# Prologue of the first batch pair reworked (direct fp32 key projection, part of the query replication moved from DMA to GpSimd) and the row-sum reciprocals moved to a later step

A Trainium2 kernel in raw Bass, reviewed for correctness before it was run.

## The reference

~~~python
import numpy as np
import jax
import jax.numpy as jnp
def _softmax(x, axis=-1):
    return jax.nn.softmax(x, axis=axis)
def _gelu(x):
    return jax.nn.gelu(x, approximate=True)
def _silu(x):
    return jax.nn.silu(x)
def _sigmoid(x):
    return jax.nn.sigmoid(x)
def _layernorm(x, axis=-1, eps=1e-05):
    m = jnp.mean(x, axis=axis, keepdims=True)
    v = jnp.var(x, axis=axis, keepdims=True)
    return (x - m) / jnp.sqrt(v + eps)
def _scatter_add(tgt, idx, src, axis=0):
    return tgt.at[idx].add(src)
def _segment_sum(src, seg, n):
    return jax.ops.segment_sum(src, seg, n)
kernel_name = 'mk_seq_preln_d1_jaxref_r8_322291'
def setup_inputs(seed: int=0):
    np.random.seed(seed)
    _w = jnp.asarray
    def _L0_attn_setup():
        import jax, jax.numpy as jnp
        import numpy as np
        D_MODEL = 128
        NUM_HEADS = 16
        D_K = D_MODEL // NUM_HEADS
        MAX_LEN = 128
        BATCH = 8
        SEQ = 128
        key = jax.random.key(seed)
        ks = jax.random.split(key, 12)
        s = 0.02
        inp = {'x': jax.random.normal(ks[0], (BATCH, SEQ, D_MODEL), dtype=jnp.float32), 'Wq': jax.random.normal(ks[1], (D_MODEL, D_MODEL), dtype=jnp.float32) * s, 'bq': jnp.zeros((D_MODEL,), dtype=jnp.float32), 'Wk': jax.random.normal(ks[2], (D_MODEL, D_MODEL), dtype=jnp.float32) * s, 'bk': jnp.zeros((D_MODEL,), dtype=jnp.float32), 'Wv': jax.random.normal(ks[3], (D_MODEL, D_MODEL), dtype=jnp.float32) * s, 'bv': jnp.zeros((D_MODEL,), dtype=jnp.float32), 'Wo': jax.random.normal(ks[4], (D_MODEL, D_MODEL), dtype=jnp.float32) * s, 'bo': jnp.zeros((D_MODEL,), dtype=jnp.float32), 'relative_k': jax.random.normal(ks[5], (2 * MAX_LEN - 1, D_K), dtype=jnp.float32), 'relative_v': jax.random.normal(ks[6], (2 * MAX_LEN - 1, D_K), dtype=jnp.float32)}
        return inp
    _L0_attn_in = _L0_attn_setup()
    def _L0_ffn_setup():
        import jax, jax.numpy as jnp
        import numpy as np
        TOP_K = 2
        def gelu(x):
            return jax.nn.gelu(x, approximate=False)
        key = jax.random.key(seed)
        ks = jax.random.split(key, 6)
        B, L, D, H, E, S = (4, 256, 128, 256, 8, 2)
        sd = 0.02
        return {'x': jax.random.normal(ks[0], (B, L, D), dtype=jnp.float32), 'router_w': jax.random.normal(ks[1], (D, E), dtype=jnp.float32) * sd, 'router_b': jnp.zeros((E,), dtype=jnp.float32), 'w1': jax.random.normal(ks[2], (E, D, H), dtype=jnp.float32) * sd, 'b1': jnp.zeros((E, H), dtype=jnp.float32), 'w2': jax.random.normal(ks[3], (E, H, D), dtype=jnp.float32) * sd, 'b2': jnp.zeros((E, D), dtype=jnp.float32), 'sw1': jax.random.normal(ks[4], (S, D, H), dtype=jnp.float32) * sd, 'sb1': jnp.zeros((S, H), dtype=jnp.float32), 'sw2': jax.random.normal(ks[5], (S, H, D), dtype=jnp.float32) * sd, 'sb2': jnp.zeros((S, D), dtype=jnp.float32)}
    _L0_ffn_in = _L0_ffn_setup()
    _d = {'L0_attn_x': _L0_attn_in['x'], 'L0_attn_Wq': _L0_attn_in['Wq'], 'L0_attn_bq': _L0_attn_in['bq'], 'L0_attn_Wk': _L0_attn_in['Wk'], 'L0_attn_bk': _L0_attn_in['bk'], 'L0_attn_Wv': _L0_attn_in['Wv'], 'L0_attn_bv': _L0_attn_in['bv'], 'L0_attn_Wo': _L0_attn_in['Wo'], 'L0_attn_bo': _L0_attn_in['bo'], 'L0_attn_relative_k': _L0_attn_in['relative_k'], 'L0_attn_relative_v': _L0_attn_in['relative_v'], 'L0_ffn_router_w': _L0_ffn_in['router_w'], 'L0_ffn_router_b': _L0_ffn_in['router_b'], 'L0_ffn_w1': _L0_ffn_in['w1'], 'L0_ffn_b1': _L0_ffn_in['b1'], 'L0_ffn_w2': _L0_ffn_in['w2'], 'L0_ffn_b2': _L0_ffn_in['b2'], 'L0_ffn_sw1': _L0_ffn_in['sw1'], 'L0_ffn_sb1': _L0_ffn_in['sb1'], 'L0_ffn_sw2': _L0_ffn_in['sw2'], 'L0_ffn_sb2': _L0_ffn_in['sb2']}
    _x0 = _d['L0_attn_x']
    _d['L0_attn_x'] = jax.random.normal(jax.random.fold_in(jax.random.key(seed), 1), (16, 512, 128), dtype=_x0.dtype)
    del _x0
    return _d
def reference(L0_attn_x, L0_attn_Wq, L0_attn_bq, L0_attn_Wk, L0_attn_bk, L0_attn_Wv, L0_attn_bv, L0_attn_Wo, L0_attn_bo, L0_attn_relative_k, L0_attn_relative_v, L0_ffn_router_w, L0_ffn_router_b, L0_ffn_w1, L0_ffn_b1, L0_ffn_w2, L0_ffn_b2, L0_ffn_sw1, L0_ffn_sb1, L0_ffn_sw2, L0_ffn_sb2):
    def _L0_attn_ref(x, Wq, bq, Wk, bk, Wv, bv, Wo, bo, relative_k, relative_v):
        import jax, jax.numpy as jnp
        import numpy as np
        D_MODEL = 128
        NUM_HEADS = 16
        D_K = D_MODEL // NUM_HEADS
        MAX_LEN = 128
        BATCH = 8
        SEQ = 128
        B, L, D = x.shape
        H, dk = (NUM_HEADS, D_K)
        Q = (x @ Wq.T + bq).reshape(B, L, H, dk).transpose(0, 2, 1, 3)
        K = (x @ Wk.T + bk).reshape(B, L, H, dk).transpose(0, 2, 1, 3)
        V = (x @ Wv.T + bv).reshape(B, L, H, dk).transpose(0, 2, 1, 3)
        rel_pos = jnp.arange(L)[None, :] - jnp.arange(L)[:, None] + (MAX_LEN - 1)
        rel_k = relative_k[rel_pos]
        rel_v = relative_v[rel_pos]
        scale = 1.0 / np.sqrt(dk).astype(np.float32)
        scores = jnp.einsum('bhld,bhrd->bhlr', Q, K) * scale
        scores = scores + jnp.einsum('bhld,lrd->bhlr', Q, rel_k)
        attn = jax.nn.softmax(scores, axis=-1)
        out = jnp.einsum('bhlr,bhrd->bhld', attn, V)
        out = out + jnp.einsum('bhlr,lrd->bhld', attn, rel_v)
        out = out.transpose(0, 2, 1, 3).reshape(B, L, D)
        return out @ Wo.T + bo
    def _L0_ffn_ref(x, router_w, router_b, w1, b1, w2, b2, sw1, sb1, sw2, sb2):
        import jax, jax.numpy as jnp
        import numpy as np
        TOP_K = 2
        def gelu(x):
            return jax.nn.gelu(x, approximate=False)
        B, L, D = x.shape
        E = router_b.shape[0]
        S = sw1.shape[0]
        xf = x.reshape(-1, D)
        sh = gelu(jnp.einsum('nd,sdh->snh', xf, sw1) + sb1[:, None, :])
        shared_out = (jnp.einsum('snh,shd->nd', sh, sw2) + sb2.sum(0)) / S
        gates = xf @ router_w + router_b
        topv, topi = jax.lax.top_k(gates, TOP_K)
        probs = jax.nn.softmax(topv, axis=-1)
        comb = jnp.einsum('nke,nk->ne', jax.nn.one_hot(topi, E, dtype=xf.dtype), probs)
        h = gelu(jnp.einsum('nd,edh->enh', xf, w1) + b1[:, None, :])
        y = jnp.einsum('enh,ehd->end', h, w2) + b2[:, None, :]
        moe_out = jnp.einsum('ne,end->nd', comb, y)
        return (shared_out + moe_out).reshape(B, L, D)
    x = L0_attn_x
    x = x + _L0_attn_ref(_layernorm(x, axis=-1), L0_attn_Wq, L0_attn_bq, L0_attn_Wk, L0_attn_bk, L0_attn_Wv, L0_attn_bv, L0_attn_Wo, L0_attn_bo, L0_attn_relative_k, L0_attn_relative_v)
    x = x + _L0_ffn_ref(_layernorm(x, axis=-1), L0_ffn_router_w, L0_ffn_router_b, L0_ffn_w1, L0_ffn_b1, L0_ffn_w2, L0_ffn_b2, L0_ffn_sw1, L0_ffn_sb1, L0_ffn_sw2, L0_ffn_sb2)
    return x
_drawn_inputs = setup_inputs
def setup_inputs(seed=0):
    import zlib
    import numpy as np
    out = dict(_drawn_inputs(seed))
    spreads = {'L0_attn_bq': (0.0, 0.703),
     'L0_attn_bk': (0.0, 0.8),
     'L0_attn_bv': (0.0, 0.358),
     'L0_attn_bo': (0.0, 0.1),
     'L0_ffn_router_b': (0.0, 0.1),
     'L0_ffn_b1': (0.0, 0.688),
     'L0_ffn_b2': (0.0, 0.1),
     'L0_ffn_sb1': (0.0, 0.689),
     'L0_ffn_sb2': (0.0, 0.1)}
    factors = {'L0_attn_Wk': 8.0, 'L0_attn_Wv': 8.0}
    for name, (base, spread) in spreads.items():
        noise = np.random.default_rng([zlib.crc32(name.encode()), seed]).standard_normal(out[name].shape)
        drawn = base * np.exp(spread * noise) if base else spread * noise
        out[name] = jnp.asarray(drawn.astype(out[name].dtype))
    for name, factor in factors.items():
        out[name] = (out[name] * factor).astype(out[name].dtype)
    return out
~~~

## The kernel before

This version passed the check below.

Parts that the change does not touch are left out, as marked.

~~~python
import math
from contextlib import ExitStack
import numpy as np
import concourse.bass as bass
from concourse import mybir
F32 = mybir.dt.float32
F16 = mybir.dt.float16
U32 = mybir.dt.uint32
U8 = mybir.dt.uint8
ALU = mybir.AluOpType
ACT = mybir.ActivationFunctionType
AX_X = mybir.AxisListType.X
P = 128
B, L, D = 16, 512, 128
H, DK = 16, 8
MAX_LEN = 128
NE, NS, HID = 8, 2, 256
EXPERTS = NS + NE
LN_EPS = 1e-5
SCALE = float(np.float32(1.0) / np.sqrt(DK).astype(np.float32))
PAIRS = B // 2
TOK = 2 * L
QT = 4
QUADS = 8
ROWS = QT * QUADS
STEPS = L // ROWS
TWOS = STEPS // 2
RT = L // P
TILES = STEPS * QUADS
REL_K = 3 * QT * DK
RK_COLS = 2 * L - QT
RV_COLS = (L - ROWS) + L
NT = B * L // P
TPB = L // P
DUOS = QUADS // 2
ROUNDS = 2
IN_ROUND = QUADS // ROUNDS
TR_BANKS = (0, 4, 5, 6)
PIECE_BANK = 1
AV_BANK = 7
GROUPS = L // P
GROUP_STEPS = P // ROWS
FAR = 2
FAR_COLS = (RT - FAR) * P
KEYS = L + FAR_COLS
START = 1
W_SCALE = 64.0
INV_SCALE = 1024.0
LOOK = 3
SLOTS = 4
M4, M16, IOTA, M8 = 0, 4, 20, 28
IDENT = 36
CONSTS = IDENT + P
AHEAD = {(8, 0): "rows0", (8, 1): "rows1", (9, 0): "keys0", (9, 1): "keys1", (11, 1): "queries0", (12, 0): "natural0",
         (12, 1): "queries1", (13, 0): "natural1", (13, 1): "relative00", (14, 0): "relative01", (14, 1): "relative10",
         (15, 0): "relative11"}
CHUNKS = 2 * EXPERTS
IN_PAIR = 5
# ... lines 59 to 61 left out
OWN = {(0, 1): "values0", (1, 0): "values1"}
FIRST_LOADS = {1: (0, 0), 2: (0, 1), 3: (0, 2), 11: (1, 0), 12: (1, 1), 13: (1, 2)}
FIRST = {(7, 0): "sums", (7, 1): "spread", (8, 0): "output", (12, 1): "hidden", (13, 1): "gates"}
# ... lines 65 to 70 left out
def attention_ffn(nc, x, w_qkv, cols, rows, wo_t, bo, rk_win, rv_win, rw, rb, w1, w2, b2,
                  sw1, sw2, sb2, b1_cols, consts, rel_scratch, out):
    with ExitStack() as ctx:
        def sb(name, shape, dt=F32):
            return ctx.enter_context(nc.sbuf_tensor(name, shape, dt))
        def sem(name):
            return ctx.enter_context(nc.semaphore(name))
        ps = ctx.enter_context(nc.psum_tensor("ps", [P, 8, 512], F32))
# ... lines 79 to 100 left out
        b1_s = sb("b1_s", [P, EXPERTS, 2])
        b2_s = sb("b2_s", [EXPERTS, D])
        half_pow = sb("half_pow", [P, 8])
        e_const = sb("e_const", [P, TPB])
        settled, settled_rows = sb("settled", [P, 1]), sb("settled_rows", [P, 4])
        stats = sb("stats", [P, 8, 6])
        mv = sb("mv", [P, 8, 2])
        var_eps = sb("var_eps", [P, 8])
        rstd = sb("rstd", [P, 8])
        xn_t = sb("xn_t", [P, TOK])
        xn_split = xn_t[:].bitcast(F16).rearrange("p (a c) -> p a c", a=2)
        q_hi = sb("q_hi", [P, TOK], F16)
        k_lo = sb("k_lo", [P, 2, KEYS], F16)
        q_twice = sb("q_twice", [P, 2, TOK], F16)
        q_f = sb("q_f", [P, TOK])
        keys = [sb(f"keys{i}", [P, 8 * KEYS], F16) for i in range(2)]
        k_both = [a[:, 0:4 * KEYS].rearrange("p (h b c) -> p h b c", h=2, b=2) for a in keys]
        k_hi = [a[:, 4 * KEYS:6 * KEYS].rearrange("p (b c) -> p b c", b=2) for a in keys]
        k_swap = [a[:, 6 * KEYS:8 * KEYS].rearrange("p (b c) -> p b c", b=2) for a in keys]
# ... lines 120 to 126 left out
        stat_lo = [sb(f"stat_lo{i}", [P, 2, QUADS, ROWS], F16) for i in range(2)]
        stat_rel = [sb(f"stat_rel{i}", [REL_K, QUADS, 4, QT, DK], F16) for i in range(2)]
        rv_step = sb("rv_step", [P, RT, ROWS * DK])
        neg_max = sb("neg_max", [P, QUADS])
        row_sum = [sb(f"row_sum{i}", [P, STEPS * QUADS]) for i in range(2)]
        inv_all = sb("inv_all", [P, 2, PAIRS * STEPS * QUADS], F16)
        head_rows, head_scaled = sb("head_rows", [P, 2, H]), sb("head_scaled", [P, 2, H])
        probs = sb("probs", [P, QUADS, L])
        probs_t = [sb(f"probs_t{i}", [P, QUADS, RT, P]) for i in range(2)]
        first_k = attn_t[:, TOK:2 * TOK].rearrange("p (b c) -> p b c", b=2)
        w1_s = attn_t[:, 3 * TOK:3 * TOK + EXPERTS * HID].rearrange("p (e h) -> p e h", e=EXPERTS)
        w2_s = attn_t[:, 3 * TOK + EXPERTS * HID:3 * TOK + 2 * EXPERTS * HID].rearrange("p (e k d) -> p e k d", e=EXPERTS, k=2)
        rk3 = probs[0:REL_K, 5:7, :].rearrange("p a c -> p (a c)")[:, 0:RK_COLS]
        v_masked = sb("v_masked", [P, 2 * ROWS, 4])
        r_masked = sb("r_masked", [P, 8, QT, DK])
        rel_o = sb("rel_o", [P, 4, 32])
        rel_t = sb("rel_t", [P, 2, P])
        spread_other = sb("spread_other", [P, QT * D], F16)
        spread_rows = [a[:, 0:QT * D].rearrange("p (l h d) -> p l h d", l=QT, h=H) for a in (q_hi, spread_other)]
# ... lines 146 to 168 left out
        b2_split = sb("b2_split", [3 * 32, D], F16)
        split = keys[0][:, 8 * L:12 * L].rearrange("p (a s c) -> p a s c", a=2, s=2)
        h_hi, h_lo = split[:, 0], split[:, 1]
        halves = probs_t[0][:].rearrange("p q r c -> p (q r c)").bitcast(F16).rearrange("p (a s k c) -> p a s k c", a=2, s=SLOTS, k=2)
        hid_h, hid_l = halves[:, 0], halves[:, 1]
        hid = probs[:].rearrange("p (e k) c -> p e k c", e=SLOTS)
        loaded, w1_loaded, w2_loaded, ffn_loaded = sem("loaded"), sem("w1_loaded"), sem("w2_loaded"), sem("ffn_loaded")
        w_high, w_low, ffn_setup = sem("w_high"), sem("w_low"), sem("ffn_setup")
        qkv_high, qkv_low, xn_low = sem("qkv_high"), sem("qkv_low"), sem("xn_low")
        setup_dve = sem("setup_dve")
        setup_pool = sem("setup_pool")
        x_landed, q_copies_landed, k_copies_landed = sem("x_landed"), sem("q_copies_landed"), sem("k_copies_landed")
        first_q_landed, first_k_landed, rk_high = sem("first_q_landed"), sem("first_k_landed"), sem("rk_high")
        x_batch_landed = sem("x_batch_landed")
        var_ready, rstd_ready, xn_ready, xn_tr = sem("var_ready"), sem("rstd_ready"), sem("xn_ready"), sem("xn_tr")
        xn_t_ready, proj_done, hi_ready = sem("xn_t_ready"), sem("proj_done"), sem("hi_ready")
        q_ready, k_ready, nat_ready = sem("q_ready"), sem("k_ready"), sem("nat_ready")
        nat_tr, q_split_low, v_ready = sem("nat_tr"), sem("q_split_low"), sem("v_ready")
        dve_link, ln_link, inv_link = sem("dve_link"), sem("ln_link"), sem("inv_link")
# ... lines 188 to 206 left out
        LOADS = 5
        FFN_LOADS = 7
        SETUP_FIRST, SETUP_DVE = 5, 8
        SETUP_POOL = 10
        POOL_LINKS = 10
        STAT_OPS = 4
        COPIES = 6
        KEY_COPIES = 12
# ... lines 215 to 234 left out
        def _(sp):
# ... lines 236 to 274 left out
                sp.dma_start(rv_step[:], blocks[:, :, 0:ROWS * DK]).then_inc(rv_landed, 16)
            def store_rel(pair, row, s):
                if s % 2 == 0:
                    return
                twos = s // 2
                sp.wait_ge(rel_t_ready, START + pair * TWOS + twos + 1)
                for a in range(4):
                    cols = slice((4 * twos + a) * P, (4 * twos + a + 1) * P)
                    sp.dma_start(rel_scratch[bass.ds(row, 32), cols], rel_t[32 * a:32 * a + 32, twos % 2, :]).then_inc(rel_stored[twos % 2], 16)
            def first_queries(cols, landed):
                def part(rows):
                    return rows.rearrange("p (b c) -> p b c", b=2)[:, :, cols]
                sp.wait_ge(hi_ready, START + 2)
                for half in range(2):
                    for copy in range(2):
                        sp.dma_start(part(q_twice[64 * copy:64 * copy + 64, half, :]), part(q_hi[64 * half:64 * half + 64, :])).then_inc(landed, 16)
                sp.wait_ge(q_low_ready, START + 2)
                for half in range(2):
                    sp.dma_start(part(q_lo_pair[64 - 64 * half:128 - 64 * half, 1, :]), part(q_lo[64 * half:64 * half + 64, :])).then_inc(landed, 16)
            def copy_queries(pair):
                sp.wait_ge(stat_ready, START + pair * STEPS * STAT_OPS)
                sp.wait_ge(hi_ready, START + pair * 4 + 4)
                for half in range(2):
                    for copy in range(2):
                        sp.dma_start(q_twice[64 * copy:64 * copy + 64, half, :], q_hi[64 * half:64 * half + 64, :]).then_inc(q_copies_landed, 16)
                sp.wait_ge(q_low_ready, START + pair * 2 + 2)
                for half in range(2):
                    sp.dma_start(q_lo_pair[64 - 64 * half:128 - 64 * half, 1, :], q_lo[64 * half:64 * half + 64, :]).then_inc(q_copies_landed, 16)
            def copy_keys(pair, parity, b):
                sp.wait_ge(k_low_ready, START + pair * 2 + b + 1)
                for half in range(2):
                    for piece, source in enumerate((k_hi[parity], k_lo)):
                        sp.dma_start(k_both[parity][64 * piece:64 * piece + 64, half, b, :], source[64 * half:64 * half + 64, b, :]).then_inc(k_copies_landed, 16)
                    sp.dma_start(k_swap[parity][64 - 64 * half:128 - 64 * half, b, :], k_hi[parity][64 * half:64 * half + 64, b, :]).then_inc(k_copies_landed, 16)
            def pair_windows(pair, parity, first, ahead):
                row = sp.snap(sp.to_reg(pair * 32))
# ... lines 311 to 357 left out
            out_rows = out.rearrange("(b t p) d -> b p t d", t=TPB, p=P)
            def store(b, slot):
                b = sp.snap(sp.to_reg(b))
                sp.wait_ge(final_ready, START + b + 1)
                sp.dma_start(out_rows[bass.ds(b, 1), :, :, :].rearrange("b p t d -> (b p) t d"), acc[:, slot, :, :]).then_inc(stored, 16)
            def load_next(b):
                sp.wait_ge(rel_nat_tr, START + b)
                sp.wait_ge(x1_var, START + b)
                load_rel(b)
            first_queries(slice(0, P), first_q_landed)
            first_keys(sp, 1, slice(0, L), first_k_landed)
            first_queries(slice(P, L), q_copies_landed)
            for b in range(2):
                first_keys(sp, b, slice(L, KEYS), k_copies_landed)
            pair_windows(0, 0, True, True)
            for i in range(PAIRS // 2 - 1):
                pair_windows(2 * i + 1, 1, False, True)
                pair_windows(2 * i + 2, 0, False, True)
            pair_windows(PAIRS - 1, 1, False, False)
            value_window(PAIRS - 1, STEPS - 1)
            row_last = sp.snap(sp.to_reg((PAIRS - 1) * 32))
# ... lines 379 to 390 left out
        def _(pool):
            nc.gpsimd.memset(half_pow[:], -0.5).then_inc(setup_pool, 1)
            nc.gpsimd.memset(e_const[:], math.e).then_inc(setup_pool, 1)
            nc.gpsimd.memset(comb[:], 1.0 / NS / W_SCALE).then_inc(setup_pool, 1)
            nc.gpsimd.memset(chosen[:], 1.0 / NS).then_inc(setup_pool, 1)
            nc.gpsimd.memset(e_pair[:], 1.0).then_inc(setup_pool, 1)
# ... lines 397 to 442 left out
            def deviations_after(b):
                pool.wait_ge(x1_var, START + b + 1)
                nc.gpsimd.tensor_tensor(var_eps[:, 0:TPB], mv[:, 0:TPB, 1], eps[:], ALU.add).then_inc(pool_link, 1)
                nc.gpsimd.tensor_tensor(neg_mean[:], mv[:, 0:TPB, 0], minus_one[:], ALU.mult).then_inc(pool_link, 1)
                pool.wait_ge(pool_link, START + b * POOL_LINKS + 2)
                nc.gpsimd.tensor_tensor(rstd[:, 0:TPB], var_eps[:, 0:TPB], half_pow[:, 0:TPB], ALU.pow).then_inc(pool_link, 1)
                pool.wait_ge(pool_link, START + b * POOL_LINKS + 3)
                nc.gpsimd.tensor_tensor(shift[:], neg_mean[:], rstd[:, 0:TPB], ALU.mult).then_inc(x1_rstd, 1)
            def gate_exponentials(b):
                pool.wait_ge(gap_ready, START + b * 2 + 2)
                nc.gpsimd.tensor_tensor(e_pair[:, :, 1], e_const[:], gap[:], ALU.pow).then_inc(pool_link, 1)
                pool.wait_ge(pool_link, START + b * POOL_LINKS + 4)
                nc.gpsimd.tensor_tensor(e_sum[:], e_pair[:, :, 0], e_pair[:, :, 1], ALU.add).then_inc(pool_link, 1)
                pool.wait_ge(pool_link, START + b * POOL_LINKS + 5)
                nc.gpsimd.tensor_tensor(e_sum[:], e_sum[:], minus_one[:], ALU.pow).then_inc(pool_link, 1)
            def low_weights(n):
                pool.wait_ge(w_high, n + 1)
                if n < EXPERTS:
                    high, low, weights = w1_h[:, n, :], w1_l[:, n, :], w1_s[:, n, :]
                else:
                    high, low, weights = w2_h[:, n - EXPERTS, :, :], w2_l[:, n - EXPERTS, :, :], w2_s[:, n - EXPERTS, :, :]
                nc.gpsimd.tensor_tensor(low, weights, high, ALU.subtract).then_inc(w_low, 1)
            def spread_heads(b):
                nc.gpsimd.tensor_tensor(spread_rows[b], head_scaled[:, b, :].unsqueeze(1).unsqueeze(3).broadcast_to([P, QT, H, DK]),
                                        m4.unsqueeze(2).unsqueeze(3).broadcast_to([P, QT, H, DK]), ALU.mult).then_inc(spread_ready, 1)
            def pair_steps(pair, first, ahead):
                if first:
                    pool.wait_ge(first_q_landed, COPIES * 16)
                else:
                    pool.wait_ge(q_copies_landed, START + (pair + 1) * COPIES * 16)
                for s in range(STEPS):
                    if first and s == GROUP_STEPS:
                        pool.wait_ge(q_copies_landed, START + COPIES * 16)
                    if s >= 2 or not first:
                        pool.wait_ge(score_done, START + (pair * STEPS + s - 1) * QUADS)
                    if s == STEPS - 1:
                        spread_relative(s)
                        spread_high(s)
                        spread_low(s)
                    else:
                        spread_high(s)
                        spread_low(s)
                        if s == 0:
                            pool.wait_ge(q_rel_ready, START + pair * 4 + 4)
                        spread_relative(s)
                    if s == 2:
# ... lines 489 to 504 left out
                    if not ahead and s == 12:
                        deviations_after(0)
                    if not ahead and s == 15:
                        gate_exponentials(0)
            deviations(0)
            for i, split in enumerate((wq_split, wk_split, wv_split)):
                pool.wait_ge(qkv_high, i + 1)
                nc.gpsimd.tensor_tensor(split[:, 1, :], w_qkv_s[:, i, :], split[:, 0, :], ALU.subtract).then_inc(qkv_low, 1)
            pool.wait_ge(setup_dve, SETUP_FIRST)
            for b in range(2):
                split_low(0, b)
            pair_steps(0, True, True)
            for i in range(PAIRS // 2 - 1):
                pair_steps(2 * i + 1, False, True)
                pair_steps(2 * i + 2, False, True)
            pair_steps(PAIRS - 1, False, False)
            def gate_weights(b, slot):
                pool.wait_ge(pool_link, START + b * POOL_LINKS + 6)
                nc.gpsimd.tensor_tensor(prob2[:], e_pair[:], e_sum[:].unsqueeze(2).broadcast_to([P, TPB, 2]), ALU.mult).then_inc(pool_link, 1)
                pool.wait_ge(pool_link, START + b * POOL_LINKS + 7)
                nc.gpsimd.tensor_tensor(pick[:], pick[:], prob2[:].unsqueeze(3).broadcast_to([P, TPB, 2, NE]), ALU.mult).then_inc(pool_link, 1)
                pool.wait_ge(pool_link, START + b * POOL_LINKS + 8)
                nc.gpsimd.tensor_tensor(chosen[:, :, NS:], pick[:, :, 0, :], pick[:, :, 1, :], ALU.add).then_inc(pool_link, 1)
                pool.wait_ge(pool_link, START + b * POOL_LINKS + 9)
                pool.wait_ge(comb_tr, START + b)
                nc.gpsimd.tensor_tensor(comb[:, slot, :, :], chosen[:], per_scale[:].unsqueeze(2).broadcast_to([P, TPB, EXPERTS]), ALU.mult)
                nc.gpsimd.tensor_copy(comb_split[:, :, 0:3:2, 0:EXPERTS], chosen[:].unsqueeze(2).broadcast_to([P, TPB, 2, EXPERTS])).then_inc(pool_link, 1)
                pool.wait_ge(pool_link, START + b * POOL_LINKS + 10)
                nc.gpsimd.tensor_tensor(comb_split[:, :, 1, 0:EXPERTS], chosen[:], comb_split[:, :, 0, 0:EXPERTS],
                                        ALU.subtract).then_inc(comb_ready, 1)
            def low_rows(b, slot, e):
                pool.wait_ge(hid_high, START + b * EXPERTS + e + 1)
                n = slot * EXPERTS + e
                nc.gpsimd.tensor_tensor(hid_l[:, n % SLOTS, :, :], hid[:, n % SLOTS, :, :], hid_h[:, n % SLOTS, :, :],
# ... lines 539 to 554 left out
        def _(act):
            def rows_t(pair, half, bank):
                act.wait_ge(xn_tr, START + pair * 2 + half + 1)
                nc.scalar.activation(xn_split[:, 0, half * L:(half + 1) * L], ps[:, bank, :], ACT.Copy).then_inc(xn_t_ready, 1)
            def plain_keys(pair, b, bank):
                act.wait_ge(proj_done, START + pair * 6 + b + 1)
                nc.scalar.activation(q_f[:, b * L:(b + 1) * L], ps[:, bank, :], ACT.Copy, scale=1.0 / W_SCALE).then_inc(k_ready, 1)
            def high_keys(pair, parity, b):
                act.wait_ge(k_ready, START + pair * 2 + b + 1)
                plain = q_f[:, b * L:(b + 1) * L]
                nc.scalar.activation(k_hi[parity][:, b, FAR_COLS:KEYS], plain, ACT.Identity, bias=bks_col[:, 0:1])
                nc.scalar.activation(k_hi[parity][:, b, 0:FAR_COLS], plain[:, FAR * P:L], ACT.Identity, bias=bk_far_col[:, 0:1]).then_inc(hi_ready, 1)
            def natural_queries(pair, b, bank):
                act.wait_ge(nat_tr, START + pair * 2 + b + 1)
                nc.scalar.activation(q_nat[:, b, :], ps[:, bank, :], ACT.Copy).then_inc(nat_ready, 1)
            def queries(pair, b, bank):
                act.wait_ge(k_low_ready, START + pair * 2 + b + 1)
                act.wait_ge(proj_done, START + pair * 6 + 2 + b + 1)
                nc.scalar.activation(q_f[:, b * L:(b + 1) * L], ps[:, bank, :], ACT.Identity, bias=bq_col[:, 0:1], scale=1.0 / W_SCALE).then_inc(q_ready, 1)
            def high_queries(pair, b):
                act.wait_ge(q_ready, START + pair * 2 + b + 1)
                nc.scalar.activation(q_hi[:, b * L:(b + 1) * L], q_f[:, b * L:(b + 1) * L], ACT.Copy).then_inc(hi_ready, 1)
            def first_high_queries(b):
                act.wait_ge(q_ready, START + b + 1)
                nc.scalar.activation(q_hi[:, b * L:(b + 1) * L], q_f[:, b * L:(b + 1) * L], ACT.Copy).then_inc(hi_ready, 1)
            def first_plain_keys(b, bank):
                act.wait_ge(proj_done, START + 2 + b + 1)
                nc.scalar.activation(first_k[:, b, :], ps[:, bank, :], ACT.Copy, scale=1.0 / W_SCALE).then_inc(k_ready, 1)
            def first_high_keys(b):
                act.wait_ge(k_ready, START + b + 1)
                nc.scalar.activation(k_hi[0][:, b, FAR_COLS:KEYS], first_k[:, b, :], ACT.Identity, bias=bks_col[:, 0:1])
                nc.scalar.activation(k_hi[0][:, b, 0:FAR_COLS], first_k[:, b, FAR * P:L], ACT.Identity, bias=bk_far_col[:, 0:1]).then_inc(hi_ready, 1)
            def high_weights(n):
                act.wait_ge(w1_loaded if n < EXPERTS else w2_loaded, (2 if n < EXPERTS else 4) * 16)
                high, weights = (w1_h[:, n, :], w1_s[:, n, :]) if n < EXPERTS else (w2_h[:, n - EXPERTS, :, :], w2_s[:, n - EXPERTS, :, :])
                nc.scalar.activation(high, weights, ACT.Copy, scale=W_SCALE)
                nc.scalar.activation(weights, weights, ACT.Copy, scale=W_SCALE).then_inc(w_high, 1)
            def relative_queries(pair, b, half, bank, first):
                if not first:
                    act.wait_ge(stat_ready, START + (pair * STEPS - 1) * STAT_OPS + 1)
                act.wait_ge(q_rel_tr, START + pair * 4 + b * 2 + half + 1)
                nc.scalar.activation(q_rel[:, :, b * 2 + half, :], bank_h(bank, 8 * P)[0:REL_K, :].rearrange("k (h q) -> k q h", h=DK),
                                     ACT.Copy).then_inc(q_rel_ready, 1)
            def evacuate(pair, s, j):
                for q in (IN_ROUND * j + 2, IN_ROUND * j + 3):
                    act.wait_ge(tr_done, START + pair * TILES + s * QUADS + q + 1)
                    nc.scalar.activation(probs_t[s % 2][:, q, :, :].rearrange("p r c -> p (r c)"), ps[:, tr_bank(q), :], ACT.Copy).then_inc(evac_act, 1)
            def exponentials(pair, parity, s, j, first):
                if s or not first:
# ... lines 604 to 659 left out
            def prepare_h(b, slot):
                act.wait_ge(hn_tr, START + b + 1)
                nc.scalar.activation(h_t[:, slot, :], ps[:, 0, :], ACT.Copy).then_inc(h_ready, 1)
                nc.scalar.activation(h_hi[:, slot, :], ps[:, 0, :], ACT.Copy).then_inc(h_ready, 1)
            def hidden(b, slot, e):
                n = slot * EXPERTS + e
                act.wait_ge(hid_low, SLOTS + b * EXPERTS + e - SLOTS + 1)
                for k in range(2):
                    act.wait_ge(up_done, START + b * 20 + e * 2 + k + 1)
                    nc.scalar.activation(hid[:, n % SLOTS, k, :], ps[:, up_bank(e, k), :], ACT.Gelu, bias=b1_s[:, e, k:k + 1],
                                         scale=1.0 / W_SCALE).then_inc(gelu_done, 1)
                act.wait_ge(down_done, SLOTS + b * EXPERTS + e - SLOTS + 1)
                act.wait_ge(gelu_done, START + b * 20 + e * 2 + 2)
                nc.scalar.activation(hid_h[:, n % SLOTS, :, :], hid[:, n % SLOTS, :, :], ACT.Copy).then_inc(hid_high, 1)
            def batch(b, slot, ahead):
                for e in range(EXPERTS):
                    hidden(b, slot, e)
                    if e == 4:
                        prepare_weights(b)
                    if ahead and e == 6:
                        normalised(b + 1, 1 - slot)
                    if ahead and e == 7:
                        prepare_h(b + 1, 1 - slot)
            def prepare_weights(b):
                act.wait_ge(comb_tr, START + b + 1)
                nc.scalar.activation(comb_t[:], bank_h(0, L)[0:3 * 32, :], ACT.Copy).then_inc(comb_t_ready, 1)
            act.wait_ge(loaded, 16 * LOADS)
            for i, (split, scale) in enumerate(((wq_split, 1.0), (wk_split, SCALE), (wv_split, 1.0))):
                nc.scalar.activation(split[:, 0, :], w_qkv_s[:, i, :], ACT.Copy, scale=W_SCALE * scale)
                nc.scalar.activation(w_qkv_s[:, i, :], w_qkv_s[:, i, :], ACT.Copy, scale=W_SCALE * scale).then_inc(qkv_high, 1)
            for half in range(2):
                rows_t(0, half, half)
            nc.scalar.activation(rk_split[:], rk3, ACT.Copy).then_inc(rk_high, 1)
            act.wait_ge(setup_dve, SETUP_FIRST)
            for b in range(2):
                first_high_queries(b)
            for b in range(2):
                first_plain_keys(b, 2 + b)
                natural_queries(0, b, 6 + b)
                first_high_keys(b)
            first_keys(act, 0, slice(0, L), first_k_landed)
            for b in range(2):
                relative_queries(0, b, 0, 2 * b, True)
            act.wait_ge(setup_dve, SETUP_DVE)
            pair_steps(0, 0, True, True)
            for i in range(PAIRS // 2 - 1):
                pair_steps(2 * i + 1, 1, False, True)
                pair_steps(2 * i + 2, 0, False, True)
            pair_steps(PAIRS - 1, 1, False, False)
# ... lines 709 to 716 left out
        def _(dve):
# ... lines 718 to 728 left out
            LN_LINKS = 16
# ... lines 730 to 739 left out
            def variances(pair):
                dve.wait_ge(ln_link, START + (pair + 1) * LN_LINKS)
                nc.vector.tensor_scalar(var_eps[:], mv[:, :, 1], LN_EPS, None, ALU.add).then_inc(var_ready, 1)
            def low_rows_t(pair, half, bank):
                dve.wait_ge(xn_t_ready, START + pair * 2 + half + 1)
                cols = slice(half * L, (half + 1) * L)
                nc.vector.tensor_tensor(xn_split[:, 1, cols], ps[:, bank, :], xn_split[:, 0, cols], ALU.subtract).then_inc(xn_low, 1)
            def low_keys(pair, parity, b):
                dve.wait_ge(hi_ready, START + pair * 4 + b + 1)
                plain = q_f[:, b * L:(b + 1) * L]
                nc.vector.scalar_tensor_tensor(k_lo[:, b, FAR_COLS:KEYS], plain, bks_col[:, 0:1], k_hi[parity][:, b, FAR_COLS:KEYS], ALU.add, ALU.subtract)
                nc.vector.scalar_tensor_tensor(k_lo[:, b, 0:FAR_COLS], plain[:, FAR * P:L], bk_far_col[:, 0:1], k_hi[parity][:, b, 0:FAR_COLS],
                                               ALU.add, ALU.subtract).then_inc(k_low_ready, 1)
            def first_normalised():
                dve.wait_ge(rstd_ready, START + 1)
                for t in range(8):
                    nc.vector.tensor_scalar(x_pair[:, t, :], x_pair[:, t, :], mv[:, t, 0:1], rstd[:, t:t + 1],
                                            ALU.subtract, ALU.mult).then_inc(xn_ready, 1)
            def first_queries(b, bank):
                dve.wait_ge(proj_done, START + b + 1)
                nc.vector.tensor_scalar(q_f[:, b * L:(b + 1) * L], ps[:, bank, :], 1.0 / W_SCALE, bq_col, ALU.mult, ALU.add).then_inc(q_ready, 1)
            def first_low_queries(b):
                dve.wait_ge(hi_ready, START + b + 1)
                cols = slice(b * L, (b + 1) * L)
                nc.vector.tensor_tensor(q_lo[:, cols], q_f[:, cols], q_hi[:, cols], ALU.subtract).then_inc(q_low_ready, 1)
            def first_low_keys(b):
                dve.wait_ge(hi_ready, START + 2 + b + 1)
                nc.vector.scalar_tensor_tensor(k_lo[:, b, FAR_COLS:KEYS], first_k[:, b, :], bks_col[:, 0:1], k_hi[0][:, b, FAR_COLS:KEYS], ALU.add, ALU.subtract)
                nc.vector.scalar_tensor_tensor(k_lo[:, b, 0:FAR_COLS], first_k[:, b, FAR * P:L], bk_far_col[:, 0:1], k_hi[0][:, b, 0:FAR_COLS],
                                               ALU.add, ALU.subtract).then_inc(k_low_ready, 1)
            def split_queries(pair, b):
                dve.wait_ge(nat_ready, START + pair * 2 + b + 1)
                natural = q_nat[:, b, :].rearrange("p (l h d) -> p h l d", l=QT, d=DK)
                nc.vector.tensor_copy(q_split[:, b, :, 0, :, :], natural).then_inc(dve_link, 1)
                dve.wait_ge(dve_link, START + pair * 2 + b + 1)
                nc.vector.tensor_copy(q_split[:, b, :, 1, :, :], q_split[:, b, :, 0, :, :]).then_inc(q_split_ready, 1)
            def first_relative_queries(b, bank):
                dve.wait_ge(q_rel_tr, START + b * 2 + 2)
                nc.vector.tensor_copy(q_rel[:, :, b * 2 + 1, :],
                                      bank_h(bank, 8 * P)[0:REL_K, :].rearrange("k (h q) -> k q h", h=DK)).then_inc(q_rel_ready, 1)
            def values(pair, b, bank):
                dve.wait_ge(proj_done, START + pair * 6 + 5 + b)
                nc.vector.scalar_tensor_tensor(v_s[:, b * 4:b * 4 + 4, :], ps[:, bank, :].rearrange("p (t c) -> p t c", t=RT), 1.0 / W_SCALE,
                                               bv_row[:].unsqueeze(1).broadcast_to([P, RT, D]), ALU.mult, ALU.add).then_inc(v_ready, 1)
            def maxima(pair, s, j):
                for i in range(IN_ROUND):
# ... lines 786 to 791 left out
            STEP_LINKS = 2
# ... lines 793 to 816 left out
            def score_round(pair, parity, s, j, first, ahead):
# ... lines 818 to 849 left out
                    if products:
                        reduce_relative(*trailing)
                else:
                    if products:
                        rel_out(*trailing)
                    evacuate(pair, s, 0)
                    if piece == "rows1":
                        low_rows_t(pair + 1, 1, PIECE_BANK)
                    evacuate(pair, s, 1)
                if (s, j) == (0, 1) and not first:
                    reciprocals(pair - 1, 1 - parity)
                if not ahead:
                    if (s, j) == (8, 1):
                        first_rows()
                    if (s, j) == (9, 0):
                        first_statistics()
                    if (s, j) == (9, 1):
                        first_aggregates()
                    if (s, j) == (13, 0):
# ... lines 869 to 963 left out
            FFN_LINKS = 9
# ... lines 965 to 1040 left out
            def setup():
                nc.vector.tensor_reduce(head_rows[:].rearrange("p b (a h) -> p (b a) h", a=2),
                                        ident.rearrange("p (c l h) -> p c h l", l=QT, h=DK), op=ALU.add, axis=AX_X).then_inc(setup_dve, 1)
                dve.wait_ge(setup_dve, SETUP_FIRST + 1)
                nc.vector.tensor_scalar(head_scaled[:], head_rows[:], 1.0 / INV_SCALE, None, ALU.mult).then_inc(setup_dve, 1)
                dve.wait_ge(rk_high, 1)
                nc.vector.tensor_tensor(rk_split[32:64, :], rk3[32:64, :], rk_split[32:64, :], ALU.subtract).then_inc(setup_dve, 1)
                dve.wait_ge(setup_pool, SETUP_POOL)
            for n in range(4):
# ... lines 1050 to 1055 left out
            first_normalised()
            for half in range(2):
                low_rows_t(0, half, half)
            for b in range(2):
                first_queries(b, 4 + b)
            for b in range(2):
                first_low_queries(b)
            for b in range(2):
                split_queries(0, b)
                first_low_keys(b)
            setup()
            for b in range(2):
                first_relative_queries(b, 2 * b + 1)
            dve.wait_ge(setup_dve, SETUP_DVE)
            pair_steps(0, 0, True, True)
            for i in range(PAIRS // 2 - 1):
                pair_steps(2 * i + 1, 1, False, True)
                pair_steps(2 * i + 2, 0, False, True)
            dve.wait_ge(ffn_loaded, 16 * FFN_LOADS)
            for row in (0, 1):
                nc.vector.tensor_scalar(b2_split[32 * row:32 * row + EXPERTS, :], b2_s[:], W_SCALE, None, ALU.mult).then_inc(ffn_setup, 1)
            nc.vector.tensor_scalar(rw_split[:, 0, :], rw_s[:], W_SCALE, None, ALU.mult).then_inc(ffn_setup, 1)
            dve.wait_ge(ffn_setup, 3)
            nc.vector.scalar_tensor_tensor(b2_split[64:64 + EXPERTS, :], b2_s[:], W_SCALE, b2_split[0:EXPERTS, :], ALU.mult, ALU.subtract).then_inc(ffn_setup, 1)
            nc.vector.scalar_tensor_tensor(rw_split[:, 1, :], rw_s[:], W_SCALE, rw_split[:, 0, :], ALU.mult, ALU.subtract).then_inc(ffn_setup, 1)
            pair_steps(PAIRS - 1, 1, False, False)
            last_step(PAIRS - 1, 1)
# ... lines 1083 to 1088 left out
        def _(pe):
# ... lines 1090 to 1447 left out
                        second_biases(b, ahead)
            for half in range(2):
                rows_t(0, half, half)
            pe.wait_ge(setup_dve, SETUP_FIRST)
            for b in range(2):
                pe.wait_ge(qkv_low, 3)
                pe.wait_ge(xn_low, START + b + 1)
                project_queries(0, b, 4 + b)
            for b in range(2):
                project_keys(0, b, 2 + b)
                natural_queries(0, b, 6 + b)
            for half in range(2):
                relative_queries(0, 0, half, half)
            pe.wait_ge(k_low_ready, START + 2)
            for half in range(2):
                relative_queries(0, 1, half, 2 + half)
            pe.wait_ge(q_rel_ready, START + 4)
            pe.wait_ge(setup_dve, SETUP_DVE)
            pe.wait_ge(first_k_landed, KEY_COPIES * 16)
# ... lines 1467 to 1501 left out
def kernel(**inputs):
# ... lines 1503 to 1508 left out
    last_k, last_v = (np.tile(given["L0_attn_relative_" + name][2 * MAX_LEN - 2], H) for name in ("k", "v"))
# ... lines 1510 to 1520 left out
    for name, a in arrays.items():
        a = np.ascontiguousarray(a)
        in_map["in_" + name] = a
        args.append(nc.dram_tensor("in_" + name, a.shape, mybir.dt.from_np(a.dtype), kind="ExternalInput").ap())
    args.append(nc.dram_tensor("rel_scratch", (B * H, L * DK), F32, kind="Internal").ap())
    args.append(nc.dram_tensor("out", (B * L, D), F32, kind="ExternalOutput").ap())
# ... lines 1527 to 1530 left out
~~~

## The change

The first pair's keys now come from one fp32 matmul per batch, of `first_wk` against an fp32 copy of the transposed rows, so the evacuation to `first_k` and the split projection drop out of the start-up path. ScalarE and VectorE then form `k_hi` and `k_lo` straight from PSUM. GpSimd makes the two same-partition query copies that the first steps need, which leaves four DMAs on `first_q_landed` in place of six. The reciprocals of the previous pair move out of the crowded step 0 to step 7, or to step 4 in the last pair.

~~~diff
--- before.py
+++ after.py
@@ -106,8 +106,9 @@
         stats = sb("stats", [P, 8, 6])
         mv = sb("mv", [P, 8, 2])
         var_eps = sb("var_eps", [P, 8])
         rstd = sb("rstd", [P, 8])
+        first_wk = sb("first_wk", [P, D])
         xn_t = sb("xn_t", [P, TOK])
         xn_split = xn_t[:].bitcast(F16).rearrange("p (a c) -> p a c", a=2)
         q_hi = sb("q_hi", [P, TOK], F16)
         k_lo = sb("k_lo", [P, 2, KEYS], F16)
@@ -132,9 +133,9 @@
         inv_all = sb("inv_all", [P, 2, PAIRS * STEPS * QUADS], F16)
         head_rows, head_scaled = sb("head_rows", [P, 2, H]), sb("head_scaled", [P, 2, H])
         probs = sb("probs", [P, QUADS, L])
         probs_t = [sb(f"probs_t{i}", [P, QUADS, RT, P]) for i in range(2)]
-        first_k = attn_t[:, TOK:2 * TOK].rearrange("p (b c) -> p b c", b=2)
+        first_xn = attn_t[:, TOK:2 * TOK]
         w1_s = attn_t[:, 3 * TOK:3 * TOK + EXPERTS * HID].rearrange("p (e h) -> p e h", e=EXPERTS)
         w2_s = attn_t[:, 3 * TOK + EXPERTS * HID:3 * TOK + 2 * EXPERTS * HID].rearrange("p (e k d) -> p e k d", e=EXPERTS, k=2)
         rk3 = probs[0:REL_K, 5:7, :].rearrange("p a c -> p (a c)")[:, 0:RK_COLS]
         v_masked = sb("v_masked", [P, 2 * ROWS, 4])
@@ -174,8 +175,9 @@
         hid = probs[:].rearrange("p (e k) c -> p e k c", e=SLOTS)
         loaded, w1_loaded, w2_loaded, ffn_loaded = sem("loaded"), sem("w1_loaded"), sem("w2_loaded"), sem("ffn_loaded")
         w_high, w_low, ffn_setup = sem("w_high"), sem("w_low"), sem("ffn_setup")
         qkv_high, qkv_low, xn_low = sem("qkv_high"), sem("qkv_low"), sem("xn_low")
+        first_rows, first_high = sem("first_rows"), sem("first_high")
         setup_dve = sem("setup_dve")
         setup_pool = sem("setup_pool")
         x_landed, q_copies_landed, k_copies_landed = sem("x_landed"), sem("q_copies_landed"), sem("k_copies_landed")
         first_q_landed, first_k_landed, rk_high = sem("first_q_landed"), sem("first_k_landed"), sem("rk_high")
@@ -280,14 +282,14 @@
                 sp.wait_ge(rel_t_ready, START + pair * TWOS + twos + 1)
                 for a in range(4):
                     cols = slice((4 * twos + a) * P, (4 * twos + a + 1) * P)
                     sp.dma_start(rel_scratch[bass.ds(row, 32), cols], rel_t[32 * a:32 * a + 32, twos % 2, :]).then_inc(rel_stored[twos % 2], 16)
-            def first_queries(cols, landed):
+            def first_queries(cols, landed, both):
                 def part(rows):
                     return rows.rearrange("p (b c) -> p b c", b=2)[:, :, cols]
                 sp.wait_ge(hi_ready, START + 2)
                 for half in range(2):
-                    for copy in range(2):
+                    for copy in range(2) if both else (1 - half,):
                         sp.dma_start(part(q_twice[64 * copy:64 * copy + 64, half, :]), part(q_hi[64 * half:64 * half + 64, :])).then_inc(landed, 16)
                 sp.wait_ge(q_low_ready, START + 2)
                 for half in range(2):
                     sp.dma_start(part(q_lo_pair[64 - 64 * half:128 - 64 * half, 1, :]), part(q_lo[64 * half:64 * half + 64, :])).then_inc(landed, 16)
@@ -363,11 +365,11 @@
             def load_next(b):
                 sp.wait_ge(rel_nat_tr, START + b)
                 sp.wait_ge(x1_var, START + b)
                 load_rel(b)
-            first_queries(slice(0, P), first_q_landed)
+            first_queries(slice(0, P), first_q_landed, False)
             first_keys(sp, 1, slice(0, L), first_k_landed)
-            first_queries(slice(P, L), q_copies_landed)
+            first_queries(slice(P, L), q_copies_landed, True)
             for b in range(2):
                 first_keys(sp, b, slice(L, KEYS), k_copies_landed)
             pair_windows(0, 0, True, True)
             for i in range(PAIRS // 2 - 1):
@@ -466,9 +468,9 @@
                 nc.gpsimd.tensor_tensor(spread_rows[b], head_scaled[:, b, :].unsqueeze(1).unsqueeze(3).broadcast_to([P, QT, H, DK]),
                                         m4.unsqueeze(2).unsqueeze(3).broadcast_to([P, QT, H, DK]), ALU.mult).then_inc(spread_ready, 1)
             def pair_steps(pair, first, ahead):
                 if first:
-                    pool.wait_ge(first_q_landed, COPIES * 16)
+                    pool.wait_ge(first_q_landed, 4 * 16)
                 else:
                     pool.wait_ge(q_copies_landed, START + (pair + 1) * COPIES * 16)
                 for s in range(STEPS):
                     if first and s == GROUP_STEPS:
@@ -510,8 +512,14 @@
             for i, split in enumerate((wq_split, wk_split, wv_split)):
                 pool.wait_ge(qkv_high, i + 1)
                 nc.gpsimd.tensor_tensor(split[:, 1, :], w_qkv_s[:, i, :], split[:, 0, :], ALU.subtract).then_inc(qkv_low, 1)
             pool.wait_ge(setup_dve, SETUP_FIRST)
+            pool.wait_ge(hi_ready, START + 2)
+            for half in range(2):
+                rows = slice(64 * half, 64 * half + 64)
+                nc.gpsimd.tensor_copy(q_twice[rows, half, :].rearrange("p (b c) -> p b c", b=2)[:, :, 0:P],
+                                      q_hi[rows, :].rearrange("p (b c) -> p b c", b=2)[:, :, 0:P]).then_inc(first_high, 1)
+            pool.wait_ge(first_high, 2)
             for b in range(2):
                 split_low(0, b)
             pair_steps(0, True, True)
             for i in range(PAIRS // 2 - 1):
@@ -576,15 +584,12 @@
                 nc.scalar.activation(q_hi[:, b * L:(b + 1) * L], q_f[:, b * L:(b + 1) * L], ACT.Copy).then_inc(hi_ready, 1)
             def first_high_queries(b):
                 act.wait_ge(q_ready, START + b + 1)
                 nc.scalar.activation(q_hi[:, b * L:(b + 1) * L], q_f[:, b * L:(b + 1) * L], ACT.Copy).then_inc(hi_ready, 1)
-            def first_plain_keys(b, bank):
+            def first_high_keys(b, bank):
                 act.wait_ge(proj_done, START + 2 + b + 1)
-                nc.scalar.activation(first_k[:, b, :], ps[:, bank, :], ACT.Copy, scale=1.0 / W_SCALE).then_inc(k_ready, 1)
-            def first_high_keys(b):
-                act.wait_ge(k_ready, START + b + 1)
-                nc.scalar.activation(k_hi[0][:, b, FAR_COLS:KEYS], first_k[:, b, :], ACT.Identity, bias=bks_col[:, 0:1])
-                nc.scalar.activation(k_hi[0][:, b, 0:FAR_COLS], first_k[:, b, FAR * P:L], ACT.Identity, bias=bk_far_col[:, 0:1]).then_inc(hi_ready, 1)
+                nc.scalar.activation(k_hi[0][:, b, FAR_COLS:KEYS], ps[:, bank, :], ACT.Identity, bias=bks_col[:, 0:1]).then_inc(k_ready, 1)
+                nc.scalar.activation(k_hi[0][:, b, 0:FAR_COLS], ps[:, bank, FAR * P:L], ACT.Identity, bias=bk_far_col[:, 0:1]).then_inc(hi_ready, 1)
             def high_weights(n):
                 act.wait_ge(w1_loaded if n < EXPERTS else w2_loaded, (2 if n < EXPERTS else 4) * 16)
                 high, weights = (w1_h[:, n, :], w1_s[:, n, :]) if n < EXPERTS else (w2_h[:, n - EXPERTS, :, :], w2_s[:, n - EXPERTS, :, :])
                 nc.scalar.activation(high, weights, ACT.Copy, scale=W_SCALE)
@@ -683,21 +688,24 @@
             def prepare_weights(b):
                 act.wait_ge(comb_tr, START + b + 1)
                 nc.scalar.activation(comb_t[:], bank_h(0, L)[0:3 * 32, :], ACT.Copy).then_inc(comb_t_ready, 1)
             act.wait_ge(loaded, 16 * LOADS)
+            nc.scalar.activation(first_wk[:], w_qkv_s[:, 1, :], ACT.Copy, scale=SCALE).then_inc(first_rows, 1)
             for i, (split, scale) in enumerate(((wq_split, 1.0), (wk_split, SCALE), (wv_split, 1.0))):
                 nc.scalar.activation(split[:, 0, :], w_qkv_s[:, i, :], ACT.Copy, scale=W_SCALE * scale)
                 nc.scalar.activation(w_qkv_s[:, i, :], w_qkv_s[:, i, :], ACT.Copy, scale=W_SCALE * scale).then_inc(qkv_high, 1)
             for half in range(2):
                 rows_t(0, half, half)
+            for half in range(2):
+                act.wait_ge(xn_low, START + half + 1)
+                nc.scalar.activation(first_xn[:, half * L:(half + 1) * L], ps[:, half, :], ACT.Copy).then_inc(first_rows, 1)
             nc.scalar.activation(rk_split[:], rk3, ACT.Copy).then_inc(rk_high, 1)
             act.wait_ge(setup_dve, SETUP_FIRST)
             for b in range(2):
                 first_high_queries(b)
             for b in range(2):
-                first_plain_keys(b, 2 + b)
                 natural_queries(0, b, 6 + b)
-                first_high_keys(b)
+                first_high_keys(b, 2 + b)
             first_keys(act, 0, slice(0, L), first_k_landed)
             for b in range(2):
                 relative_queries(0, b, 0, 2 * b, True)
             act.wait_ge(setup_dve, SETUP_DVE)
@@ -761,12 +769,12 @@
             def first_low_queries(b):
                 dve.wait_ge(hi_ready, START + b + 1)
                 cols = slice(b * L, (b + 1) * L)
                 nc.vector.tensor_tensor(q_lo[:, cols], q_f[:, cols], q_hi[:, cols], ALU.subtract).then_inc(q_low_ready, 1)
-            def first_low_keys(b):
+            def first_low_keys(b, bank):
                 dve.wait_ge(hi_ready, START + 2 + b + 1)
-                nc.vector.scalar_tensor_tensor(k_lo[:, b, FAR_COLS:KEYS], first_k[:, b, :], bks_col[:, 0:1], k_hi[0][:, b, FAR_COLS:KEYS], ALU.add, ALU.subtract)
-                nc.vector.scalar_tensor_tensor(k_lo[:, b, 0:FAR_COLS], first_k[:, b, FAR * P:L], bk_far_col[:, 0:1], k_hi[0][:, b, 0:FAR_COLS],
+                nc.vector.scalar_tensor_tensor(k_lo[:, b, FAR_COLS:KEYS], ps[:, bank, :], bks_col[:, 0:1], k_hi[0][:, b, FAR_COLS:KEYS], ALU.add, ALU.subtract)
+                nc.vector.scalar_tensor_tensor(k_lo[:, b, 0:FAR_COLS], ps[:, bank, FAR * P:L], bk_far_col[:, 0:1], k_hi[0][:, b, 0:FAR_COLS],
                                                ALU.add, ALU.subtract).then_inc(k_low_ready, 1)
             def split_queries(pair, b):
                 dve.wait_ge(nat_ready, START + pair * 2 + b + 1)
                 natural = q_nat[:, b, :].rearrange("p (l h d) -> p h l d", l=QT, d=DK)
@@ -855,9 +863,9 @@
                     evacuate(pair, s, 0)
                     if piece == "rows1":
                         low_rows_t(pair + 1, 1, PIECE_BANK)
                     evacuate(pair, s, 1)
-                if (s, j) == (0, 1) and not first:
+                if (s, j) == (7 if ahead else 4, 1) and not first:
                     reciprocals(pair - 1, 1 - parity)
                 if not ahead:
                     if (s, j) == (8, 1):
                         first_rows()
@@ -1061,9 +1069,9 @@
             for b in range(2):
                 first_low_queries(b)
             for b in range(2):
                 split_queries(0, b)
-                first_low_keys(b)
+                first_low_keys(b, 2 + b)
             setup()
             for b in range(2):
                 first_relative_queries(b, 2 * b + 1)
             dve.wait_ge(setup_dve, SETUP_DVE)
@@ -1453,9 +1461,10 @@
                 pe.wait_ge(qkv_low, 3)
                 pe.wait_ge(xn_low, START + b + 1)
                 project_queries(0, b, 4 + b)
             for b in range(2):
-                project_keys(0, b, 2 + b)
+                pe.wait_ge(first_rows, b + 2)
+                nc.tensor.matmul(ps[:, 2 + b, :], first_wk[:], first_xn[:, b * L:(b + 1) * L], start=True, stop=True).then_inc(proj_done, 1)
                 natural_queries(0, b, 6 + b)
             for half in range(2):
                 relative_queries(0, 0, half, half)
             pe.wait_ge(k_low_ready, START + 2)
~~~

## The check

The check is the build for the chip, then a run in the instruction-level simulator with its race detector on. The run must end, and the outputs must be finite and agree with the reference within bounds. The ways it can end:

A. it passes
B. a data race: two accesses to the same memory (SBUF, PSUM or DRAM) that nothing orders, a PSUM bank conflict among them
C. a semaphore race: a wait that different increments can meet, or an increment or clear that is not ordered with a wait and can change what the wait sees
D. deadlock or hang: instructions wait on each other for ever, whether the build finds the cycle, the simulator stops, or the run times out
E. NaN or inf turns up in an output or on the way
F. wrong values: finite, but they differ from the reference by more than the check allows
G. a read of memory that was never written or still holds another tile's data, or an access out of bounds
H. the build refuses the kernel: no space, an operand or instruction that the hardware rules do not allow, or a check of the builder such as low-precision accumulation
I. the chip stops the program with an error

## The review, before the run

**New fp32 key path.** ACT increments `first_rows` once for `first_wk` and once per half of `first_xn`, reaching 1, 2, 3. PE waits for `b + 2`, that is 2 and 3. The semaphore has no START offset on either side and ACT is its only writer. `first_wk` reads `w_qkv_s[:, 1, :]` before the loop scales it in place on the same engine. That is the read-then-overwrite pattern the loop already had.

**Banks 0 and 1.** ACT copies `ps[:, half, :]` only after `act.wait_ge(xn_low, START + half + 1)`, so VectorE's `low_rows_t` has left that bank. PE next writes these banks in `relative_queries(0, 0, half, half)`. That is after its own wait for `first_rows` = 3, so the new ACT reads are finished.

**Banks 2 and 3.** PE writes them and increments `proj_done` once per batch, as `project_keys` must have done for the count of six per pair. ACT reads after `START + 2 + b + 1`. VectorE reads after `hi_ready` at `START + 2 + b + 1`, which ACT's second read of that bank raises, so the two never share a bank. PE refills the banks after `pe.wait_ge(k_low_ready, START + 2)`, after both readers.

**`k_ready` and `hi_ready`.** ACT still raises each exactly twice for the pair-0 keys, so the `START + pair * 2 + b + 1` waits of later pairs hold. `k_ready` now rises before the far-column read, but the visible bank reuse depends on `k_low_ready`.

**`first_xn`.** It takes the slice of `attn_t` that held `first_k`. Pair 1 reuses that slice much later, behind PE work issued after these matmuls.

**Scale and layout.** The old value was `W_SCALE * SCALE * K / W_SCALE`; the new one is `SCALE * K` directly. Biases are unchanged. Both operands have the input dimension on partitions. N = 512 fp32 fills exactly one bank, and each VectorE instruction has one PSUM input.

**Query copies.** SP now sends only `copy = 1 - half`; Pool writes rows `64 * half` of plane `half`, which is the missing combination. DMAs on `first_q_landed` are 2 + 2 = 4, matching `4 * 16`. The `both=True` call still issues 6, matching `COPIES`. Pool waits for `hi_ready` at `START + 2` before reading `q_hi`, and for `first_high` = 2 before using the result. Pool's columns 0:128 of each batch are disjoint from the P:L DMAs, and its partitions are disjoint from the other 0:P DMAs. Pair 1's overwrites come after `stat_ready`, hence after Pool.

**Deadlock.** ACT does `natural_queries` before `first_high_keys`. PE issues key matmul 0, natural 0, key matmul 1, natural 1, and none of these waits on `first_high_keys`. VectorE needs `nat_ready` and then `hi_ready`, in ACT's own order. Pool's new wait depends on queries, whose `qkv_low` increments Pool has already issued. No cycle appears.

**Reciprocals.** They read `row_sum[1 - parity]`, which is next written in the following pair, so step 7 is early enough. In the last pair they run at (4, 1), before `"sums"` at (7, 0). Each pair still runs them once.

**Names.** VectorE calls a function `first_rows()`. It is local to that block, and VectorE does not use the semaphore. In Pool, `rows` becomes a local that hides the kernel argument, which would matter only if hidden Pool code reads that argument.

**Least trust.** `first_wk` adds 512 bytes per partition to an SBUF layout that already aliases heavily, and the total cannot be computed from what is shown. Next come an unseen wait on `first_q_landed` for six copies, which would hang, and an unseen clash with the name `first_rows` on PE or ACT, which would stop the build.

Chances: A 78%, B 5%, C 2%, D 5%, E 1%, F 2%, G 1%, H 5%, I 1%.

Forecast: A.

## The result

The version passed the check. It also gave the right result on a Trainium2 chip.

## An earlier try

An earlier version of this change failed with a data race:

~~~text
PsumBankConflict: PSUM bank conflict (core 0): Activation READ(ps) and the earlier DVE READ(ps) both use PSUM bank 0, partitions 0-31, and nothing orders them: the earlier instruction is DVE instruction #35 and engine Activation is only synchronized with DVE instructions through #34. Two engines may not access one 2048-byte PSUM bank within the same 32-partition quadrant at the same time, reads included and whether or not their bytes overlap (here partitions 0-127 on DVE and 0-127 on Activation): the bank is one single-ported RAM per partition and the hardware does not arbitrate. On trn2 the NEFF runs to completion and NRT reports TRAINIUM_NC_ERROR_TYPE_PSUM_COLLISION (NRT_EXEC_COMPLETED_WITH_ERR, code 1004), a colliding read can return corrupted data and a colliding Activation or DVE write is mostly dropped; measured for every pairing of a PE write, an Activation read or write and a DVE read or write in one block, clean across quadrants and across banks. Order the two with a semaphore wait, or put them on different banks. (neuron-cc's scheduler fences such pairs, in a pass concourse does not run; Tile serializes the accesses to each PSUM bank.)
[cut]
~~~

From that version to this one:

~~~diff
--- before.py
+++ after.py
@@ -463,19 +463,18 @@
                     high, low, weights = w1_h[:, n, :], w1_l[:, n, :], w1_s[:, n, :]
                 else:
                     high, low, weights = w2_h[:, n - EXPERTS, :, :], w2_l[:, n - EXPERTS, :, :], w2_s[:, n - EXPERTS, :, :]
                 nc.gpsimd.tensor_tensor(low, weights, high, ALU.subtract).then_inc(w_low, 1)
             def spread_heads(b):
                 nc.gpsimd.tensor_tensor(spread_rows[b], head_scaled[:, b, :].unsqueeze(1).unsqueeze(3).broadcast_to([P, QT, H, DK]),
                                         m4.unsqueeze(2).unsqueeze(3).broadcast_to([P, QT, H, DK]), ALU.mult).then_inc(spread_ready, 1)
             def pair_steps(pair, first, ahead):
                 if first:
-                    pool.wait_ge(first_high, 2)
                     pool.wait_ge(first_q_landed, 4 * 16)
                 else:
                     pool.wait_ge(q_copies_landed, START + (pair + 1) * COPIES * 16)
                 for s in range(STEPS):
                     if first and s == GROUP_STEPS:
                         pool.wait_ge(q_copies_landed, START + COPIES * 16)
                     if s >= 2 or not first:
                         pool.wait_ge(score_done, START + (pair * STEPS + s - 1) * QUADS)
                     if s == STEPS - 1:
@@ -513,18 +512,19 @@
             for i, split in enumerate((wq_split, wk_split, wv_split)):
                 pool.wait_ge(qkv_high, i + 1)
                 nc.gpsimd.tensor_tensor(split[:, 1, :], w_qkv_s[:, i, :], split[:, 0, :], ALU.subtract).then_inc(qkv_low, 1)
             pool.wait_ge(setup_dve, SETUP_FIRST)
             pool.wait_ge(hi_ready, START + 2)
             for half in range(2):
                 rows = slice(64 * half, 64 * half + 64)
                 nc.gpsimd.tensor_copy(q_twice[rows, half, :].rearrange("p (b c) -> p b c", b=2)[:, :, 0:P],
                                       q_hi[rows, :].rearrange("p (b c) -> p b c", b=2)[:, :, 0:P]).then_inc(first_high, 1)
+            pool.wait_ge(first_high, 2)
             for b in range(2):
                 split_low(0, b)
             pair_steps(0, True, True)
             for i in range(PAIRS // 2 - 1):
                 pair_steps(2 * i + 1, False, True)
                 pair_steps(2 * i + 2, False, True)
             pair_steps(PAIRS - 1, False, False)
             def gate_weights(b, slot):
                 pool.wait_ge(pool_link, START + b * POOL_LINKS + 6)
@@ -690,18 +690,19 @@
                 nc.scalar.activation(comb_t[:], bank_h(0, L)[0:3 * 32, :], ACT.Copy).then_inc(comb_t_ready, 1)
             act.wait_ge(loaded, 16 * LOADS)
             nc.scalar.activation(first_wk[:], w_qkv_s[:, 1, :], ACT.Copy, scale=SCALE).then_inc(first_rows, 1)
             for i, (split, scale) in enumerate(((wq_split, 1.0), (wk_split, SCALE), (wv_split, 1.0))):
                 nc.scalar.activation(split[:, 0, :], w_qkv_s[:, i, :], ACT.Copy, scale=W_SCALE * scale)
                 nc.scalar.activation(w_qkv_s[:, i, :], w_qkv_s[:, i, :], ACT.Copy, scale=W_SCALE * scale).then_inc(qkv_high, 1)
             for half in range(2):
                 rows_t(0, half, half)
             for half in range(2):
+                act.wait_ge(xn_low, START + half + 1)
                 nc.scalar.activation(first_xn[:, half * L:(half + 1) * L], ps[:, half, :], ACT.Copy).then_inc(first_rows, 1)
             nc.scalar.activation(rk_split[:], rk3, ACT.Copy).then_inc(rk_high, 1)
             act.wait_ge(setup_dve, SETUP_FIRST)
             for b in range(2):
                 first_high_queries(b)
             for b in range(2):
                 natural_queries(0, b, 6 + b)
                 first_high_keys(b, 2 + b)
             first_keys(act, 0, slice(0, L), first_k_landed)
~~~

## Why

The run ended, no race was reported and the values agreed. The earlier try shows which part of the change was fragile.

**Banks 0 and 1.** In the old prologue ScalarE read the transposed rows in each bank once, in `rows_t`, and raised `xn_t_ready`. VectorE then read the same bank in `low_rows_t`, behind its wait on `xn_t_ready`. The change adds a second ScalarE read, `nc.scalar.activation(first_xn[:, half * L:(half + 1) * L], ps[:, half, :], ACT.Copy)`. The old semaphore orders only ScalarE's first read before VectorE's.

Without a new wait, ScalarE could finish both `rows_t` calls and return to bank 0 while VectorE was still reading it. The tool reported this pair: an Activation read and an earlier DVE read of bank 0, with Activation synchronised with DVE only through #34 while the conflicting read is #35. The line `act.wait_ge(xn_low, START + half + 1)` closes it, because `low_rows_t` raises `xn_low` on the reading instruction. The new wait makes no cycle: ScalarE raises `xn_t_ready` for both halves before it waits, and `low_rows_t` needs nothing later from ScalarE.

**PE into banks 0 and 1.** ScalarE raises `first_rows` to 1 with `first_wk`, then to 2 and 3 with the halves of `first_xn`. PE waits for `b + 2`, which is 2 and then 3, before it reaches `relative_queries(0, 0, half, half)`. Both ScalarE reads are then done. A wait of `b + 1` would let the first matmul start with only `first_wk` written (not run).

**Banks 2 and 3.** ScalarE reads each bank twice and raises `hi_ready` on the second read. VectorE waits for `START + 2 + b + 1` before its own two reads and raises `k_low_ready` on its last. PE writes those banks again after `pe.wait_ge(k_low_ready, START + 2)`. That older wait now also covers VectorE as a direct reader of the banks.

**Counts.** `k_ready` moved to the first activation of `first_high_keys` and still rises twice for pair 0. Dropping it would leave the later `START + pair * 2 + b + 1` waits two short (not run). With `both` false, SP sends two copies from `q_hi` and two from `q_lo`, which matches `4 * 16`. Keeping `COPIES * 16` would ask for 96 where 64 arrive (not run).

**Coverage.** SP writes the half-plane with `copy = 1 - half`, and GpSimd writes partitions `64 * half` of plane `half`. Together they fill columns 0:P of `q_twice` for both batches.

**Scale.** `first_wk` takes `SCALE` from the unscaled weights, before the loop multiplies `w_qkv_s` in place by `W_SCALE * SCALE`. Taking it after the loop would make the keys, before the bias, about 22.6 times too large (not run).

**Reciprocals.** The moved call runs at (7, 1) in pairs 1 to 6 and at (4, 1) in pair 7, each time for the previous pair. In pair 7 that is before `"sums"` at (7, 0).

**Not settled.** The earlier try differs in a second place: `pool.wait_ge(first_high, 2)` stood at the head of `pair_steps` and now stands before `split_low`. No run isolates that move, so whether it was needed is unknown. Several readers of `q_twice`, `attn_t` and the reciprocals lie in lines left out. For those the passing run is the evidence.

## On a chip

This version also gave the right result on a chip, so what stays open is chiefly the interleavings and inputs that run did not meet. According to the Trainium skill's page "PSUM — Partial Sum Buffer", the hardware neither arbitrates nor stalls when two engines access one bank and quadrant at the same time. Safety in banks 0 to 3 therefore rests on the semaphore lines in the code, not on one clean run.

## The review in hindsight

The forecast was right. The step that decided it is "ACT copies `ps[:, half, :]` only after `act.wait_ge(xn_low, START + half + 1)`, so VectorE's `low_rows_t` has left that bank." That is the ordering whose absence failed the earlier try. The review also followed the same banks on to PE's next write and closed that with `first_rows` = 3. The treatment of banks 2 and 3 is equally sound: `hi_ready` is traced from ScalarE's second read to VectorE, and `k_low_ready` from VectorE to PE.

One statement is inexact. "Each pair still runs them once" overlooks `not first`: pair 0 skips that call, and pair p handles pair p - 1. The conclusion about the reciprocals does not change.

Its least trust went to SBUF space and to waits it could not see, and the build and run closed both. The place that had failed before was the second ScalarE visit to bank 0 (bank 1 has the same pattern), which the review closed but did not rank as the delicate one.

## What to carry to other kernels

When a change adds another read of a PSUM bank, list every engine that touches that bank between its two PE writes and find the semaphore that orders each pair, reads against reads included. A semaphore that an engine raises on its first visit to a bank says nothing about its second visit. When copies move from DMA to an engine, recount the DMA increments against every visible wait, and check that the two writers together cover every block.
